# A change to a kernel

A Trainium2 kernel in raw Bass. Each change is traced through the code before it is run; then its result is given, and at the end why.

## The inputs

The reference program's inputs, by name, type and shape:

~~~text
x: float32 [4096, 128]
adj: float32 [4096, 4096]
L0_gnn_x2: float32 [4096, 128]
L0_gnn_eps1: float32 [1]
L0_gnn_eps2: float32 [1]
L0_gnn_W1: float32 [3, 128, 128]
L0_gnn_b1: float32 [3, 128]
L0_gnn_W2: float32 [3, 128, 128]
L0_gnn_b2: float32 [3, 128]
L0_gnn_Wm: float32 [128, 256]
L0_gnn_bm: float32 [128]
L1_gnn_W: float32 [128, 128]
L1_gnn_b: float32 [128]
~~~

## The kernel

This version passes the check below. Parts that the changes do not touch are left out, as marked.

~~~python
from contextlib import ExitStack
import concourse.bass as bass
from concourse import mybir
F32 = mybir.dt.float32
F32R = mybir.dt.float32r
ALU = mybir.AluOpType
ACT = mybir.ActivationFunctionType
P = 128
N = 4096
QUARTERS = 4
QW = N // QUARTERS
KB = QW // P
HB = KB // 2
JB = N // P
PAIRS = JB // 2
CW = 512
CH = QW // CW
M = 2 * CH
LAYERS = 3
RAW = 4
RAW2 = 4
SPLIT = 4
SPLIT2 = SPLIT + 2
LN_EPS = 1e-5
LAST = QUARTERS - 1
QUADS = tuple((0, 1, LAST * 2 + c) + tuple(m for m in range(2, JB // 4) if m != LAST * 2 + c) for c in range(CH))
HALF_UNITS = JB // CH
TW = CW // 2
# ... lines 29 to 31 left out
W2_AT = W1_AT + LAYERS * P
WM_AT = W2_AT + LAYERS * P
WO_AT = WM_AT + 2 * P
BM_AT = WO_AT + P
BO_AT = BM_AT + P
# ... lines 37 to 43 stand in the diff
PE_PROJECT = 1
PE_WARM = 8
AHEAD_OF_PE = (SPLIT, SPLIT2)
ACT_EVACUATE = (2, 2)
ACT_RELU = ({k + SPLIT: l for k, l in PE_DENSE[0].items()}, {7: 0, 9: 1, 10: 2})
DVE_RESIDUAL = (PE_MERGE[0] + SPLIT, PE_MERGE[1] + SPLIT)
STATISTICS = (2, 2)
TB = 32
GROUPS = P // TB
DVE_AGGREGATE = tuple(k + 1 + KB // s for k, s in zip(DVE_RESIDUAL, STATISTICS))
# ... lines 54 to 63 stand in the diff
NORM_BLOCKS = (2, 2)
ACT_ROUND_Y = tuple(k + 1 for k in DVE_MAKE_Y)
DVE_SPLIT_Y = tuple(k + 2 for k in DVE_MAKE_Y)
DVE_SECOND_BASE = DVE_SPLIT_Y[:2] + (JB + 26, 2 * JB + 28)
AHEAD = 3
AHEAD2 = 5
DVE_RESIDUAL2 = PE_PROJECT + SPLIT2
# ... lines 71 to 77 left out
X_PIECE_START = [2 * P * P * sum(k1 - k0 for _, k0, k1 in X_PIECES[:i]) for i in range(len(X_PIECES))]
FIRST_TILE = [(0, 0, 0), (0, 0, 2), (0, 1, 0), (0, 1, 2), (0, 0, 1), (1, 0, 0),
              (1, 1, 0), (1, 0, 1), (0, 1, 1), (1, 1, 1), (1, 0, 2), (1, 1, 2)]
SECOND_TILE = [(b, c, k) for c in range(CH) for b in range(2) for k in (0, 2)]
SECOND_TILE += [(b, c, 1) for c in range(CH) for b in range(2)]
WOVEN = 3 * KB
# ... lines 84 to 90 stand in the diff
        def sem(name):
            return ctx.enter_context(nc.semaphore(name))
        x1hi = sb("x1hi", [P, QUARTERS, QW], F32R)
        x1lo = sb("x1lo", [P, QUARTERS, QW], F32R)
        with ExitStack() as first_use:
            x2s = first_use.enter_context(nc.sbuf_tensor("x2s", [P, QUARTERS, 2, QW], F32R))
            hlo = first_use.enter_context(nc.sbuf_tensor("hlo", [P, M, CW], F32R))
        raw2 = sb("raw2", [P, RAW2, 2, QW])
        yt = sb("yt", [P, KB, P])
        outn = sb("outn", [P, QW])
        with ExitStack() as first_layer:
            rowsum = first_layer.enter_context(nc.sbuf_tensor("rowsum", [P, QW], F32))
            turned = first_layer.enter_context(nc.sbuf_tensor("turned", [P, QW], F32))
        alo_extra = sb("alo_extra", [P, SPLIT2 - SPLIT, QW], F32R)
        x2hi, x2lo = x2s[:, :, 0, :], x2s[:, :, 1, :]
        xn = sb("xn", [P, QUARTERS, QW])
# ... lines 107 to 113 stand in the diff
        ahi = sb("ahi", [P, SPLIT, QW], F32R)
        alo = sb("alo", [P, SPLIT, QW], F32R)
        hhi = sb("hhi", [P, M, CW], F32R)
        xb = sb("xb", [P, KB, P])
        z = sb("z", [P, KB, P])
        whi = sb("whi", [P, WM_AT], F32R)
        wlo = sb("wlo", [P, WM_AT], F32R)
        identity = sb("identity", [P, P])
        blank = sb("blank", [P, P])
        par = sb("par", [P, PARAMS])
        partial = sb("partial", [P, QW // TB])
        regrouped = sb("regrouped", [P, GROUPS, QW // TB])
        together = sb("together", [P, QW // TB])
        own = sb("own", [P, QW // TB])
        my_group = sb("my_group", [P, QW // TB])
# ... lines 129 to 145 left out
        ps = [ctx.enter_context(nc.psum_tensor(f"ps{i}", [P, CW], F32)) for i in range(M)]
        pd = ctx.enter_context(nc.psum_tensor("pd", [P, M, CW], F32))
        merged = pd[:, 0:2, :].rearrange("p c (k d) -> p (c k) d", d=P)
        merged_last = lambda k: pd[:, 1 + max(k + 1 - TAIL[2][0], 0), (k % 4) * P:(k % 4 + 1) * P] if k >= HB else merged[:, k, :]
# ... lines 150 to 154 left out
        even_in = [None] + [sem(f"even_in{p}") for p in range(1, RAW)]
        raw_in = [sem(f"raw_in{i}") for i in range(RAW)]
        raw2_in = [sem(f"raw2_in{i}") for i in range(RAW2)]
        unit_in = [sem(f"unit_in{i}") for i in range(RAW + RAW2)]
# ... lines 159 to 166 left out
        block_used = sem("block_used")
        ax_done = sem("ax_done")
        h_ready = sem("h_ready")
        hhi_ready = sem("hhi_ready")
# ... lines 171 to 176 stand in the diff
        partial_ready = sem("partial_ready")
        scratch_written = sem("scratch_written")
        regrouped_in = sem("regrouped_in")
        together_ready = sem("together_ready")
# ... lines 181 to 183 left out
        z_ready = sem("z_ready")
# ... lines 185 to 192 left out
        xn_ready = sem("xn_ready")
# ... lines 194 to 209 left out
        const_step = sem("const_step")
        const_ready = sem("const_ready")
        warm_ready = sem("warm_ready")
        blank_ready = sem("blank_ready")
# ... lines 214 to 219 stand in the diff
            at = X_PIECE_START[i]
            if i == 0:
                return x12[at:at + P * 2 * (k1 - k0) * P].rearrange("(t p w) -> t p w", p=P, t=2)
            return x12[at:at + P * 2 * (k1 - k0) * P].rearrange("(p t w) -> p t w", p=P, t=2)
        def wait(eng, s, value):
            if not isinstance(value, int) or value > 0:
                eng.wait_ge(s, value)
# ... lines 227 to 235 left out
        def raw_tile(layer, n):
            p = n // 2
            if layer == 0:
                return raw[:, p % RAW, n % 2, :]
            p = SLOT1[p % (RAW + RAW2)]
            return raw[:, p, n % 2, :] if p < RAW else raw2[:, p - RAW, n % 2, :]
        def wait_raw1(eng, q, n):
            s, turn = SLOT1[n // 2 % (RAW + RAW2)], n // 2 // (RAW + RAW2)
            per_quarter = 16 * PAIRS // (RAW + RAW2)
            if s < RAW:
                eng.wait_ge(raw_in[s], q * per_quarter + 16 * (QUARTERS * PAIRS // RAW + turn + 1))
            else:
                eng.wait_ge(raw2_in[s - RAW], q * per_quarter + 16 * (turn + 1))
# ... lines 249 to 271 left out
        def used_ahead(layer, q, n):
            at = q * JB + (layer * QUARTERS * JB + n + 1)
# ... lines 274 to 286 left out
        def _(sp):
            def load_x(i):
                q, k0, k1 = X_PIECES[i]
                if q == 2:
                    sp.wait_ge(x_split, 2 * 3)
                if q == 3:
                    sp.wait_ge(x_split, 2 * 5)
                place = 2 * (q % 2)
                sp.dma_start(xn[:, place:place + 2, k0 * P:k1 * P], x_piece(i)).then_inc(x_in[i], 16)
            _, k0, k1 = X_PIECES[0]
            for c in range(CH):
                sp.dma_start(raw[:, 0, 0, c * CW:(c + 1) * CW], head[c]).then_inc(half_in[c], 16)
                if c == CH - 1:
                    sp.dma_start(xn[:, 1, k0 * P:k1 * P], x_piece(0)[1]).then_inc(x2_in, 16)
            sp.dma_start(raw[:, 0, 1], early[0]).then_inc(raw_in[0], 16)
            load_x(1)
            for p in range(1, RAW):
                sp.dma_start(raw[:, p, 0], early[2 * p - 1]).then_inc(even_in[p], 16)
                sp.dma_start(raw[:, p, 1], early[2 * p]).then_inc(raw_in[p], 16)
# ... lines 306 to 309 left out
            sp.dma_start(par[:, :], params).then_inc(params_in, 16)
            def load(dst, p):
                src = a_t[p] if isinstance(p, int) else a_t[bass.ds(p, 1)].rearrange("o p t i -> (o p) t i")
                return sp.dma_start(dst, src)
            def load0(g, s):
                sp.wait_ge(raw_used, g * RAW + (s + 1 - RAW))
                load(raw[:, s], g * RAW + s).then_inc(raw_in[s], 16)
            def load2(g):
                sp.wait_ge(block_used, (QUARTERS - 1) * JB + (g + 1) * KB)
                load(raw2[:, g], SLOT1.index(RAW + g)).then_inc(raw2_in[g], 16)
            def spread_partial(q):
                sp.wait_ge(partial_ready, q + 1)
                sp.dma_start(scratch, partial[:, :]).then_inc(scratch_written, 16)
            def gather_partial(q):
                sp.wait_ge(scratch_written, q * 16 + 16)
                source = scratch.rearrange("(g r) b -> r g b", g=GROUPS)
                for to in range(GROUPS):
                    sp.dma_start(regrouped[to * TB:(to + 1) * TB, :, :], source).then_inc(regrouped_in, 16)
            def load_base(q):
                if q is not 0:
# ... lines 330 to 335 stand in the diff
                for i in range(count):
                    for s in range(RAW):
# ... lines 338 to 343 stand in the diff
                        load_base(q)
            for g in (1, 2):
                for s in range(RAW):
                    load0(g, s)
                load_x(4 + g)
            for s in range(RAW):
                load0(3, s)
            load_base(0)
            with sp.Fori(1, QUARTERS - 1) as q:
# ... lines 353 to 355 left out
            for s in range(RAW):
# ... lines 357 to 361 left out
            for s in range(RAW):
                sp.wait_ge(raw_used, groups * RAW + s + 1 - RAW)
# ... lines 364 to 368 left out
            def load1(g, i):
                s = SLOT1[i]
                sp.wait_ge(lo_ready, g * (2 * (RAW + RAW2)) + (QUARTERS * JB + 2 * (i + 1 - RAW - RAW2)))
# ... lines 372 to 388 left out
            for m in range(PAIRS):
# ... lines 390 to 392 left out
                sp.wait_ge(lo_ready, QUARTERS * JB + 2 * (LAST * PAIRS + m + 1 - RAW - RAW2))
                dst, landed = (raw[:, s], raw_in[s]) if s < RAW else (raw2[:, s - RAW], raw2_in[s - RAW])
                for r, done in enumerate((unit_in[i], landed)):
                    sp.dma_start(dst[:, r, :].rearrange("p (t w) -> p t w", w=CW),
                                 a_t[pair + r][:, :, c * CW:(c + 1) * CW]).then_inc(done, 16)
            for g, (k0, k1) in enumerate(TAIL):
                sp.wait_ge(tail_ready[g], 1)
                sp.dma_start(out[LAST][:, k0 * P:k1 * P], outn[:, k0 * P:k1 * P]).then_inc(tail_written, 16)
            sp.wait_ge(tail_written, 16 * len(TAIL))
        @block.tensor
        def _(pe):
            def products(q, layer, n, stationary, first_wait, place=None):
                pq, pn = place or (q, n)
                at = pq * JB + (layer * QUARTERS * JB + pn + 1)
# ... lines 407 to 420 left out
                if not (first or second):
                    wait(pe, hi_ready, at)
                lo_seen = first or second
                for b, c, k in order:
                    if k == 1 and not lo_seen:
                        wait(pe, lo_ready, at)
# ... lines 427 to 442 left out
                    mm = pe.matmul(ps[bank + (CH * (q % 2) if layer else 0)][:, :], block_of(w, n), a[c],
                                   start=(n == 0 and k == 0), stop=(n == JB - 1 and k == 1))
                    if n == JB - 1 and k == 1 and (b, c) != banks[-1]:
                        mm.then_inc(ay_done if layer else ax_done, 1)
                mm.then_inc(block_used, 1)
# ... lines 448 to 457 stand in the diff
                        mm = pe.matmul(pd[:, m, :], w[:, at:at + P], a[:, m, :], start=(k == 0),
                                       stop=(k == len(passes) - 1))
                    mm.then_inc(dense_done, 1)
            def merge(q):
                wait(pe, h_ready, q * (4 * M) + 4 * M)
                for k in range(KB):
                    for b in range(2):
                        mm = pe.matmul(merged[:, k, :], h[:, CH * b + k // 4, (k % 4) * P:(k % 4 + 1) * P],
                                       par[:, WM_AT + b * P:WM_AT + (b + 1) * P],
# ... lines 467 to 479 stand in the diff
                    if before is not None:
                        wait(pe, h_ready, before * (4 * M) + (bank + 1))
                for n in range(JB):
                    if before is None and n and n in X_PIECE_AT:
# ... lines 484 to 490 stand in the diff
                for k in blocks:
                    to, first = (merged_last(k), blocks[0]) if q is LAST else (merged[:, k, :], k - k % 4)
                    mm = pe.matmul(to, h[:, k // 4, (k % 4) * P:(k % 4 + 1) * P],
                                   par[:, WO_AT:WO_AT + P], start=(k == first),
                                   stop=(k % 4 == 3 or k == blocks[-1]), skip_group_check=True)
                mm.then_inc(project_done, 1)
            def unit_products(n, cols, open_bank, bank, opens, closes):
                c, j = unit(n)
                hi, lo = ring_hi(1, LAST, n), ring_lo(1, LAST, n)
                for t in range(2):
                    at = slice(t * CW + cols.start, t * CW + cols.stop)
                    for k, (w, a) in enumerate(((x1hi, hi), (x1lo, hi), (x1hi, lo))):
                        if open_bank and t == 0 and k == 2:
                            pe.wait_ge(lo_ready, (QUARTERS + LAST) * JB + n + 1)
                        mm = pe.matmul(bank, block_of(w, j + t), a[:, at], start=(n == opens and t == 0 and k == 0),
                                       stop=(n == closes and t == 1 and k == 2), skip_group_check=True)
                return mm
            def last_quarter():
                for n in range(JB - SPLIT):
# ... lines 510 to 513 left out
                    mm = unit_products(n, slice(0, CW), True, ps[CH + c][:, :], c * HALF_UNITS, (c + 1) * HALF_UNITS - 1)
                    mm.then_inc(block_used, 1)
# ... lines 516 to 519 left out
                for half in range(2):
                    for n in range(JB - SPLIT, JB):
                        if half == 0:
                            pe.wait_ge(hi_ready, (QUARTERS + LAST) * JB + n + 1)
                        mm = unit_products(n, slice(half * TW, (half + 1) * TW), half == 0, ps[(3, 0)[half]][:, 0:TW],
                                           (None, JB - SPLIT)[half], JB - 1)
                        if half:
                            mm.then_inc(block_used, 1)
                            if n == JB - SPLIT:
                                project(LAST, 2, range(*TAIL[1]))
                    if half == 0:
                        mm.then_inc(ay_done, 1)
            def layer1_first():
                for p in range(2 * JB):
# ... lines 534 to 536 left out
                    products(q, 1, n, ((x1hi, x1lo),),
                             lambda bank: pe.wait_ge(h_ready, LAST * 4 * M + CH * q + bank + 1), divmod(p, JB))
                    if p < JB:
                        mlp_step(LAST, p, 1)
                    if p == FIRST_ENDS + 1 + PE_PROJECT:
                        project(0)
            def layer1_quarter(q, before):
                for n in range(JB):
                    products(q, 1, n, ((x1hi, x1lo),),
                             lambda bank: pe.wait_ge(ay_copied, (q - 2) * CH + (bank + 1)))
                    if n == PE_PROJECT:
                        project(before)
            pe.wait_ge(blank_ready, 1)
            for k in range(PE_WARM):
                pe.matmul(pd[:, 3, 0:P], blank[:, :], blank[:, :], start=True, stop=True)
            layer0_quarter(0, None)
# ... lines 553 to 560 stand in the diff
            last_quarter()
            for i, k in enumerate(range(*TAIL[2])):
                pe.wait_ge(ay_added, i + 1)
                project(LAST, 3, (k,))
        @block.scalar
        def _(act):
            def round_x(i, pair=(0, 1)):
                q, k0, k1 = X_PIECES[i]
                act.wait_ge(x_in[i] if i else x2_in, 16)
                for b in pair:
                    act.activation(x_hi_parts[b][:, q, k0 * P:k1 * P], xn[:, 2 * (q % 2) + b, k0 * P:k1 * P],
                                   ACT.Copy).then_inc(x_hi, 1)
            def round_a(q, layer, n):
                p = n // 2
                if layer == 0:
                    start = isinstance(q, int) and q == 0 and p < RAW
                    if start and n < 2:
                        for c in range(CH):
# ... lines 579 to 582 left out
                            act.activation(ahi[:, n, c * CW:(c + 1) * CW], raw[:, 0, n, c * CW:(c + 1) * CW],
                                           ACT.Copy).then_inc((hi_half, hi_ready)[c], 1)
# ... lines 585 to 589 left out
                    elif n % 2 == 0 or start:
                        act.wait_ge(raw_in[p % RAW], q * (16 * PAIRS // RAW) + 16 * (p // RAW + 1))
# ... lines 592 to 599 left out
                        if n // KB == q:
                            act.wait_ge(identity_added, identities(q, n))
                if layer == 1 and q == 0 and n == SPLIT2 - 1:
                    act.wait_ge(turned_ready, QUARTERS)
# ... lines 604 to 610 stand in the diff
                    if m < M - 1:
                        wait(act, ax_done, q * (M - 1) + (m + 1))
                    else:
# ... lines 614 to 626 stand in the diff
                                       bias=par[:, at:at + 1]).then_inc(hhi_ready, 1)
            def normalise(done, dst, ready, blocks):
                wait(act, norm_ready, done)
                for k in blocks:
                    i = act.activation(dst(k), z[:, k, :], ACT.Identity,
# ... lines 632 to 646 stand in the diff
                elif at <= n < at + KB // size:
                    if isinstance(q, int):
                        to = lambda k: xn[:, q, k * P:(k + 1) * P]
                    else:
                        to = lambda k: xn[:, bass.ds(q, 1), k * P:(k + 1) * P].rearrange("p o d -> p (o d)")
                    normalise(q + 1, to, xn_ready, range(size * (n - at), size * (n - at + 1)))
            def last_y(blocks):
# ... lines 654 to 656 left out
                for k in blocks:
                    i = act.activation(yt[:, k, :], z[:, k, :], ACT.Identity,
                                       scale=y_scale[:, k:k + 1], bias=y_shift[:, k:k + 1])
                if k == KB - 1:
                    i.then_inc(yt_ready, 1)
            def round_y(g):
                act.wait_ge(yt_ready, g + 1)
                act.wait_ge(block_used, (QUARTERS - 1) * JB + KB * (g + 1))
                act.activation(x1hi[:, g, :], yt[:, :, :].rearrange("p k d -> p (k d)"),
                               ACT.Copy).then_inc(yhi_ready, 1)
            def copy_ay(q):
                for c in range(CH):
# ... lines 669 to 672 left out
                    act.activation(h[:, c, :], ps[c + CH * (q % 2)][:, :], ACT.Copy).then_inc(ay_copied, 1)
            def square(q, blocks):
# ... lines 675 to 677 left out
                for k in blocks:
                    act.activation(outn[:, k * P:(k + 1) * P], z[:, k, :], ACT.Square, bias=nmean[:, k:k + 1],
                                   accum_out=squares[:, k:k + 1]).then_inc(squares_ready, 1)
            to_outn = lambda k: outn[:, k * P:(k + 1) * P]
# ... lines 682 to 685 left out
            def store(q):
                wait(act, out_ready, q * 2 + 2)
                act.dma_start(out[q], outn[:, :]).then_inc(out_written, 16)
            def layer0_quarter(q, before):
# ... lines 690 to 696 stand in the diff
                        round_y(ACT_ROUND_Y.index(n))
            def quarter_done(q, n):
                if n == ACT_COPY_AY:
                    copy_ay(q)
# ... lines 701 to 706 left out
            def layer1_first():
                for p in range(2 * JB):
                    round_a(p // JB, 1, p % JB)
                    if p < JB:
                        mlp_step(LAST, p, 1)
                    if p == ACT_ROUND_Y[LAST]:
                        round_y(LAST)
                    if ACT_NORM_LAST <= p < ACT_NORM_LAST + KB:
                        normalise(QUARTERS, lambda k: xn[:, LAST, k * P:(k + 1) * P], xn_ready, (p - ACT_NORM_LAST,))
                    quarter_done(0, p - FIRST_ENDS - 1)
            def layer1_quarter(q, before):
                for n in range(JB):
                    round_a(q, 1, n)
                    if before == 1:
                        quarter_done(0, n + 2 * JB - FIRST_ENDS - 1)
                    quarter_done(before, n)
                    if q == LAST and n == HALF_UNITS + SPLIT2 - 1:
                        act.wait_ge(block_used, (QUARTERS + LAST) * JB + HALF_UNITS)
                        act.activation(h[:, 0, :], ps[2][:, :], ACT.Copy).then_inc(ay_copied, 1)
            _, k0, k1 = X_PIECES[0]
            act.dma_start(xn[:, 0, k0 * P:k1 * P], x_piece(0)[0]).then_inc(x_in[0], 16)
            layer0_quarter(0, None)
# ... lines 729 to 734 stand in the diff
            layer1_first()
            for q in range(2, QUARTERS):
                layer1_quarter(q, q - 1)
            act.wait_ge(ay_done, LAST + 1)
            act.activation(h[:, 1, 0:TW], ps[3][:, 0:TW], ACT.Copy).then_inc(ay_copied, 1)
            act.activation(h[:, 1, TW:CW], ps[3][:, TW:CW], ACT.Copy).then_inc(ay_copied, 1)
            act.wait_ge(out_written, 16 * LAST)
            for g in range(2):
                act.wait_ge(norm_ready, 2 * QUARTERS + g)
                for k in range(*TAIL[g]):
                    i = act.activation(to_outn(k), z[:, k, :], ACT.Identity,
                                       scale=rstd[:, k:k + 1], bias=nshift[:, k:k + 1])
                i.then_inc(tail_ready[g], 1)
        @block.vector
        def _(dve):
            def split_x(i, pair=(0, 1)):
                q, k0, k1 = X_PIECES[i]
                for b in pair:
# ... lines 753 to 756 left out
                    dve.tensor_tensor(x_lo_parts[b][:, q, k0 * P:k1 * P], xn[:, 2 * (q % 2) + b, k0 * P:k1 * P],
                                      as_f32(x_hi_parts[b][:, q, k0 * P:k1 * P]), ALU.subtract).then_inc(x_split, 1)
            def split_a(q, layer, n):
                if layer == 0 and n < 2 and isinstance(q, int) and q == 0:
                    for c in range(CH):
                        dve.wait_ge((hi_half, hi_ready)[c], n + 1)
                        dve.tensor_tensor(alo[:, n, c * CW:(c + 1) * CW], raw[:, 0, n, c * CW:(c + 1) * CW],
                                          as_f32(ahi[:, n, c * CW:(c + 1) * CW]),
                                          ALU.subtract).then_inc((lo_half, lo_ready)[c], 1)
# ... lines 766 to 769 left out
                dve.tensor_tensor(ring_lo(layer, q, n), raw_tile(layer, n),
                                  as_f32(ring_hi(layer, q, n)), ALU.subtract).then_inc(lo_ready, 1)
            def sum_rows(q, n):
                tile = raw_tile(0, n)
                if n == 1:
                    wait(dve, raw_used, q * PAIRS)
                    dve.tensor_tensor(rowsum[:, :], raw[:, 0, 0, :], tile, ALU.add).then_inc(raw_used, 1)
                elif n % 2 == 0 and n:
                    wait(dve, raw_used, q * PAIRS + n // 2)
                    dve.tensor_tensor(rowsum[:, :], rowsum[:, :], tile, ALU.add).then_inc(rowsum_step, 1)
                elif n % 2:
                    wait(dve, rowsum_step, q * (PAIRS - 1) + n // 2)
                    to = rowsum_all if n == JB - 1 else rowsum
                    dve.tensor_tensor(to[:, :], rowsum[:, :], tile, ALU.add).then_inc(raw_used, 1)
# ... lines 784 to 790 stand in the diff
                wait(dve, xb_in, q * 16 + 16)
# ... lines 792 to 800 stand in the diff
            def add_turned(q):
                wait(dve, turned_ready, q + 1)
                lines = (outn if q is LAST else turned)[:, :].rearrange("p (b r) -> p b r", r=TB)
                dve.tensor_reduce(partial[:, :], lines,
                                  mybir.AxisListType.X, ALU.add).then_inc(partial_ready, 1)
            def degrees(q):
                wait(dve, regrouped_in, (q + 1) * (16 * GROUPS))
                dve.tensor_reduce(together[:, :], regrouped[:, :, :].rearrange("p g b -> p b g"),
                                  mybir.AxisListType.X, ALU.add).then_inc(together_ready, 1)
# ... lines 810 to 812 left out
                dve.tensor_reduce(degree[:, :], own[:, :].rearrange("p (k g) -> p k g", g=GROUPS),
                                  mybir.AxisListType.X, ALU.add).then_inc(degree_ready, 1)
                wait(dve, degree_ready, q + 1)
                dve.tensor_scalar(degc[:, :], degree[:, :], 1.0, TINY, ALU.add, ALU.max).then_inc(deg_ready, 1)
                dve.tensor_scalar(degpos[:, :], degree[:, :], 1.0, 0.0, ALU.add, ALU.is_gt).then_inc(deg_ready, 1)
            def degree_factors(q):
                wait(dve, degpow_ready, q + 1)
                wait(dve, deg_ready, q * 2 + 2)
                to = dall[:, q, :] if isinstance(q, int) else dall[:, bass.ds(q, 1), :].rearrange("p o k -> p (o k)")
                dve.tensor_tensor(to, degpow[:, :], degpos[:, :], ALU.mult).then_inc(d_ready, 1)
            def statistics(done, blocks):
                if blocks[0] == 0:
                    wait(dve, z_ready, done)
# ... lines 826 to 829 left out
            def aggregate(blocks=range(KB), last=None):
                for k in blocks:
                    i = dve.bn_aggr(mv[:, k, :], stats[:, k, :])
                    if k == (blocks[-1] if last is None else last):
                        i.then_inc(stats_ready, 1)
            def variances(aggregated, r=slice(0, KB)):
                wait(dve, stats_ready, aggregated)
                dve.tensor_scalar(vareps[:, r], mv[:, r, 1], LN_EPS, None, ALU.add).then_inc(var_ready, 1)
            def shifts(done, r=slice(0, KB)):
# ... lines 839 to 873 stand in the diff
                        dve.wait_ge(norm_ready, QUARTERS)
                        dve.tensor_tensor(y_scale[:, :], rstd[:, :], dall[:, LAST, :], ALU.mult).then_inc(y_scales_ready, 1)
                        dve.tensor_tensor(y_shift[:, :], nshift[:, :], dall[:, LAST, :], ALU.mult).then_inc(y_scales_ready, 1)
            def make_y(g):
                dve.wait_ge(xn_ready, 2 * (g + 1))
# ... lines 879 to 881 left out
                else:
                    dve.wait_ge(dense_done, (QUARTERS - 1) * LAYERS * M)
                d = dall[:, g, :].rearrange("p (k o) -> p k o", o=1).to_broadcast([P, KB, P])
                dve.tensor_tensor(yt[:, :, :], quarter(xn, g), d, ALU.mult).then_inc(yt_ready, 1)
            def split_y(g):
                dve.wait_ge(yhi_ready, g + 1)
                dve.tensor_tensor(quarter(x1lo, g), yt[:, :, :], as_f32(quarter(x1hi, g)),
                                  ALU.subtract).then_inc(y_ready, 1)
            def second_base(g):
                dve.tensor_tensor(quarter(xn, g), quarter(xn, g), bias_rows(BO_AT), ALU.add).then_inc(base_ready, 1)
# ... lines 892 to 899 left out
            def add_identity(q, n):
# ... lines 901 to 903 left out
                dve.tensor_tensor(square, square, identity[:, :], ALU.add).then_inc(identity_added, 1)
            def add_identities_last(n):
                wait_unit(dve, n)
                for at in squares_of(n):
                    square = raw_tile(1, n)[:, at:at + P]
                    dve.tensor_tensor(square, square, identity[:, :], ALU.add).then_inc(identity_added, 1)
            def residual2(q, k):
                if k == 0:
                    dve.wait_ge(project_done, q + 1)
                    dve.wait_ge(base_ready, q + 1)
                    dve.wait_ge(xn_ready, 2 * QUARTERS)
                    wait(dve, out_ready, q * 2)
                i = dve.scalar_tensor_tensor(out=z[:, k, :], in0=merged[:, k, :], scalar=dall[:, q, k:k + 1],
                                             in1=xn[:, q, k * P:(k + 1) * P], op0=ALU.mult, op1=ALU.add,
                                             accum_out=zsum[:, k:k + 1])
                if k == KB - 1:
                    i.then_inc(z_ready, 1)
            def finish_step(q, n):
                if 0 <= n - DVE_RESIDUAL2 < KB:
                    residual2(q, n - DVE_RESIDUAL2)
                if n == DVE_STATISTICS2:
                    wait(dve, z_ready, q + (QUARTERS + 1))
                    dve.tensor_scalar(nmean[:, :], zsum[:, :], -1.0 / P, None, ALU.mult).then_inc(nmean_ready, 1)
                if n == DVE_VARIANCE2:
                    wait(dve, squares_ready, (q + 1) * KB)
                    dve.tensor_scalar(vareps[:, :], squares[:, :], 1.0 / P, LN_EPS,
                                      ALU.mult, ALU.add).then_inc(var_ready, 1)
                if n == DVE_SHIFT2:
                    wait(dve, rstd_ready, q + (QUARTERS + 1))
                    wait(dve, nmean_ready, q + 1)
# ... lines 934 to 947 stand in the diff
                        y_step(n, range(QUARTERS - 1))
                        if n >= JB - KB:
                            add_identity(0, n + KB - JB)
            def layer1_first():
                for p in range(2 * JB):
                    split_a(p // JB, 1, p % JB)
                    if p < JB:
                        mlp_step(LAST, p, 1)
# ... lines 956 to 965 left out
            def layer1_quarter(q, before):
                for n in range(JB):
                    split_a(q, 1, n)
                    if before == 1:
                        finish_step(0, n + 2 * JB - FIRST_ENDS - 1)
                    finish_step(before, n)
# ... lines 972 to 985 left out
            layer0_quarter(0, None)
            dve.wait_ge(const_ready, 2 + GROUPS)
            dve.wait_ge(params_in, 16)
# ... lines 989 to 994 stand in the diff
            layer1_first()
            for q in range(2, QUARTERS):
                layer1_quarter(q, q - 1)
            dve.wait_ge(base_ready, QUARTERS)
            dve.wait_ge(xn_ready, 2 * QUARTERS)
            dve.wait_ge(out_ready, LAST * 2)
            for g, (k0, k1) in enumerate(TAIL):
                if g == 2:
                    dve.wait_ge(ay_copied, LAST * CH + 3)
                    dve.wait_ge(block_used, 2 * QUARTERS * JB)
                    for k in range(k0, k1):
                        at = (k - HB) * P
                        dve.tensor_tensor(h[:, 1, at:at + P], ps[0][:, at - TW:at - TW + P], h[:, 1, at:at + P],
                                          ALU.add).then_inc(ay_added, 1)
                    shifts(2 * QUARTERS + 1, slice(*TAIL[1]))
                for k in range(k0, k1):
                    if k == k0 or g == 2:
                        dve.wait_ge(project_done, LAST + 1 + g + (k - k0))
                    i = dve.scalar_tensor_tensor(out=z[:, k, :], in0=merged_last(k), scalar=dall[:, LAST, k:k + 1],
                                                 in1=xn[:, LAST, k * P:(k + 1) * P], op0=ALU.mult, op1=ALU.add)
                i.then_inc(z_ready, 1)
                dve.wait_ge(z_ready, QUARTERS + LAST + 1 + g)
# ... lines 1017 to 1030 left out
        def _(pool):
# ... lines 1032 to 1046 left out
            for g in range(GROUPS):
                pool.memset(of_group[g * TB:(g + 1) * TB, :, g], 1.0).then_inc(const_ready, 1)
            pool.wait_ge(const_ready, 2 + GROUPS)
# ... lines 1050 to 1059 left out
def kernel(**inputs):
# ... lines 1061 to 1064 left out
    a = x["adj"].reshape(QUARTERS, P, KB, QUARTERS, P, KB // 2, 2)
    a_t = np.ascontiguousarray(a.transpose(0, 3, 5, 4, 6, 2, 1)).reshape(QUARTERS * PAIRS, P, 2, QW)
    def layers(w):
        return w.transpose(2, 0, 1).reshape(P, LAYERS * P)
    rows = lambda v: np.broadcast_to(v.reshape(1, -1), (P, v.size))
    params = np.ascontiguousarray(np.concatenate([
        layers(x["L0_gnn_W1"]), layers(x["L0_gnn_W2"]),
# ... lines 1072 to 1077 stand in the diff
    x12 = np.stack([x["x"].reshape(QUARTERS, P, QW), x["L0_gnn_x2"].reshape(QUARTERS, P, QW)], axis=2)
    arrays = {
        "a_t": a_t,
        "head": head,
        "early": early,
        "x12": np.concatenate([(x12[q].transpose(1, 0, 2) if i == 0 else x12[q])[:, :, k0 * P:k1 * P].reshape(-1)
                               for i, (q, k0, k1) in enumerate(X_PIECES)]),
        "rows": np.ascontiguousarray(x["x"].reshape(QUARTERS, P, QW)),
        "params": params,
    }
    nc = bacc.Bacc("TRN2", target_bir_lowering=False, num_devices=1)
# ... lines 1089 to 1094 stand in the diff
~~~

## The check

Each version is built for the chip and then run in the instruction-level simulator with its race detector on. The run must end, and the outputs must be finite and agree with the reference within bounds. A version can fail by a data race, a semaphore race, a deadlock, NaN or inf, wrong values, a read of memory that it has not written, or a refusal by the build. The simulator fills memory that was never written with NaN and refuses most reads of bytes that still belong to an earlier tile.

## Change 1, to the kernel above

~~~diff
--- before.py
+++ after.py
@@ -37,7 +37,8 @@
 B1_AT = BO_AT + P
 B2_AT = B1_AT + LAYERS
 EPS_AT = B2_AT + LAYERS
-PARAMS = EPS_AT + 2
+BMC_AT = EPS_AT + 2
+PARAMS = BMC_AT + 1
 PE_DENSE = ({3: 0, 5: 1, 8: 2}, {4: 0, 6: 1, 8: 2})
 PE_MERGE = (10, 10)
 DVE_SPLIT_H = {3: (0, 0), 4: (0, 2), 5: (1, 0), 6: (1, 2), 8: (2, 0), 9: (2, 2)}
@@ -54,10 +55,16 @@
 DVE_DEGREES = (DVE_RESIDUAL[0] + 1, 13)
 DVE_FACTORS = (DVE_AGGREGATE[0] + 2, 16)
 ACT_NORM_LAST = 32
+PE_MERGE_ACROSS = 11
+ACT_MERGED = PE_MERGE_ACROSS + SPLIT
+DVE_MERGED = ACT_MERGED + 1
+DVE_RESIDUAL_ACROSS = 22
+STATISTICS_ACROSS = 4
+DVE_AGGREGATE_ACROSS = DVE_RESIDUAL_ACROSS + 1 + KB // STATISTICS_ACROSS
+ACT_NORM_ACROSS = DVE_AGGREGATE_ACROSS + 3
 DVE_TURN = (5, 2)
 DVE_BASE = 10
 DVE_BASE_LAST = 25
-DVE_SHIFT = tuple(k + 2 for k in DVE_AGGREGATE)
 ACT_NORM = (22, 24)
 ACT_COPY_AY = 3
 DVE_MAKE_Y = (KB + 4, 2 * KB + 4, 3 * KB + 3, 27)
@@ -84,7 +91,7 @@
 FIRST_ENDS = JB + KB - 1
 SLOT1 = (4, 5, 0, 1, 6, 2, 3, 7)
 X_AFTER = {1: 1, 3: 2, 5: 3, 8: 4, 13: 5, 20: 6}
-def build(nc, a_t, head, early, x12, rows, params, scratch, out):
+def build(nc, a_t, head, early, x12, rows, params, scratch, scratch_merged, out):
     with ExitStack() as ctx:
         def sb(name, shape, dt=F32):
             return ctx.enter_context(nc.sbuf_tensor(name, shape, dt))
@@ -107,7 +114,11 @@
         raw = sb("raw", [P, RAW, 2, QW])
         with ExitStack() as until_turned:
             rowsum_all = until_turned.enter_context(nc.sbuf_tensor("rowsum_all", [P, QW], F32))
-        ahi_extra = [sb(f"ahi_extra{i}", [P, QW], F32R) for i in range(SPLIT2 - SPLIT)]
+        ahi_extra = [sb("ahi_extra0", [P, QW], F32R)]
+        with ExitStack() as first_merges:
+            wmhi = first_merges.enter_context(nc.sbuf_tensor("wmhi", [P, 2 * P], F32R))
+            wmlo = first_merges.enter_context(nc.sbuf_tensor("wmlo", [P, 2 * P], F32R))
+        ahi_extra.append(sb("ahi_extra1", [P, QW], F32R))
         with ExitStack() as whole:
             h = whole.enter_context(nc.sbuf_tensor("h", [P, M, CW], F32))
         h_rest = sb("h_rest", [P, M, CW], F32R)
@@ -171,6 +182,12 @@
         hlo_ready = sem("hlo_ready")
         dense_done = sem("dense_done")
         merge_done = sem("merge_done")
+        merged_out = sem("merged_out")
+        merged_turned = sem("merged_turned")
+        merged_spread = sem("merged_spread")
+        merged_in = sem("merged_in")
+        wmhi_ready = sem("wmhi_ready")
+        wmlo_ready = sem("wmlo_ready")
         xb_in = sem("xb_in")
         xb_ready = sem("xb_ready")
         turned_ready = sem("turned_ready")
@@ -214,6 +231,7 @@
         gain_ready = sem("gain_ready")
         whi_ready = sem("whi_ready")
         wlo_ready = sem("wlo_ready")
+        splits_ahead = lambda q: (LAST * LAYERS + LAST - 1) * M if q is LAST else q * ((LAYERS + 1) * M)
         as_f32 = lambda ap: ap.bitcast(F32)
         def x_piece(i):
             _, k0, k1 = X_PIECES[i]
@@ -330,6 +348,15 @@
                     sp.wait_ge(z_ready, q)
                 src = rows[q] if isinstance(q, int) else rows[bass.ds(q, 1)].rearrange("o p w -> (o p) w")
                 sp.dma_start(xb[:, :, :], src.rearrange("p (k d) -> p k d", d=P)).then_inc(xb_in, 16)
+            def spread_merged(q):
+                sp.wait_ge(merged_turned, q + 1)
+                sp.dma_start(scratch_merged, turned[:, :]).then_inc(merged_spread, 16)
+            def gather_merged(q):
+                sp.wait_ge(merged_spread, q * 16 + 16)
+                source = scratch_merged.rearrange("(a r) (k b s) -> b r k a s", a=GROUPS, b=GROUPS, s=TB)
+                for b in range(GROUPS):
+                    to = h[b * TB:(b + 1) * TB, CH:M, :].rearrange("p c (k a s) -> p (c k) a s", a=GROUPS, s=TB)
+                    sp.dma_start(to, source[b]).then_inc(merged_in, 16)
             groups = QUARTERS * PAIRS // RAW
             per_quarter = PAIRS // RAW
             def load_quarter(q, count):
@@ -338,6 +365,10 @@
                         load0(q * per_quarter + i, s)
                         if i == 2 and s == 0:
                             gather_partial(q - 1)
+                        if q is not LAST and i == 2 and s == RAW - 1:
+                            spread_merged(q - 1)
+                        if q is not LAST and i == 3 and s == 0:
+                            gather_merged(q - 1)
                     if i == 1:
                         spread_partial(q - 1)
                     if i == 3:
@@ -448,10 +479,10 @@
             def dense(q, l, plan):
                 for m in range(M):
                     if plan == 0:
-                        wait(pe, hlo_ready, q * (LAYERS * M) + (M * l + m + 1))
+                        wait(pe, hlo_ready, splits_ahead(q) + (M * l + m + 1))
                         passes = ((whi, hhi), (whi, hlo), (wlo, hhi))
                     else:
-                        wait(pe, hlo_ready, q * (LAYERS * M) + (M * l + m + 1))
+                        wait(pe, hlo_ready, splits_ahead(q) + (M * l + m + 1))
                         passes = ((whi, hhi), (whi, h_rest), (wlo, hhi))
                     at = (W1_AT, W2_AT)[m // CH] + l * P
                     for k, (w, a) in enumerate(passes):
@@ -467,13 +498,23 @@
                                        start=(k % 4 == 0 and b == 0), stop=(k % 4 == 3 and b == 1),
                                        skip_group_check=True)
                 mm.then_inc(merge_done, 1)
-            def mlp_step(q, n, plan):
+            def merge_across(q):
+                for c in range(CH):
+                    for b in range(2):
+                        wait(pe, hlo_ready, splits_ahead(q) + (M * LAYERS + CH * b + c + 1))
+                        for w, a in ((wmhi, hhi), (wmhi, hlo), (wmlo, hhi)):
+                            mm = pe.matmul(pd[:, c, :], w[:, b * P:(b + 1) * P], a[:, CH * b + c, :],
+                                           start=(b == 0 and w is wmhi and a is hhi), stop=(b == 1 and w is wmlo))
+                mm.then_inc(merge_done, 1)
+            def mlp_step(q, n, plan, turned=False):
                 if n in PE_DENSE[plan]:
                     if n == min(PE_DENSE[plan]):
                         wait(pe, raw_used, q * PAIRS + PAIRS)
                         wait(pe, z_ready, q)
                     dense(q, PE_DENSE[plan][n], plan)
-                if n == PE_MERGE[plan]:
+                if turned and n == PE_MERGE_ACROSS:
+                    merge_across(q)
+                if not turned and n == PE_MERGE[plan]:
                     merge(q)
             def layer0_quarter(q, before):
                 def empty(bank):
@@ -484,7 +525,7 @@
                         pe.wait_ge(x_split, 2 * X_PIECE_AT[n] + 2)
                     products(q, 0, n, ((x1hi, x1lo), (x2hi, x2lo)), empty)
                     if before is not None:
-                        mlp_step(before, n, 0)
+                        mlp_step(before, n, 0, q is not LAST)
             def project(q, chunks=CH, blocks=range(KB)):
                 wait(pe, ay_copied, q * CH + chunks)
                 pe.wait_ge(z_ready, q + QUARTERS)
@@ -553,8 +594,10 @@
             pe.wait_ge(const_ready, 2 + GROUPS)
             pe.wait_ge(params_in, 16)
             pe.wait_ge(wlo_ready, 1)
-            with pe.Fori(1, QUARTERS) as q:
+            pe.wait_ge(wmlo_ready, 1)
+            with pe.Fori(1, QUARTERS - 1) as q:
                 layer0_quarter(q, q - 1)
+            layer0_quarter(LAST, LAST - 1)
             layer1_first()
             for q in range(2, QUARTERS - 1):
                 layer1_quarter(q, q - 1)
@@ -604,7 +647,7 @@
                 wait(act, block_used, used_ahead(layer, q, n))
                 act.activation(ring_hi(layer, q, n), raw_tile(layer, n), ACT.Copy).then_inc(hi_ready, 1)
             def round_h(q, l, m):
-                wait(act, h_ready, q * (4 * M) + (M * l + m + 1))
+                wait(act, h_ready, q * ((LAYERS + 1) * M) + (M * l + m + 1))
                 act.activation(hhi[:, m, :], h[:, m, :], ACT.Copy).then_inc(hhi_ready, 1)
             def evacuate(q):
                 for m in range(M):
@@ -614,13 +657,13 @@
                         wait(act, block_used, q * JB + JB)
                     act.activation(h[:, m, :], ps[m][:, :], ACT.Identity,
                                    scale=gain[:, m // CH:m // CH + 1]).then_inc(h_ready, 1)
-            def relu(q, l, plan):
+            def relu(q, l, plan, turned):
                 for m in range(M):
                     wait(act, dense_done, q * (LAYERS * M) + (M * l + m + 1))
                     at = (B1_AT, B2_AT)[m // CH] + l
                     act.activation(h[:, m, :], pd[:, m, :], ACT.Relu,
                                    bias=par[:, at:at + 1]).then_inc(h_ready, 1)
-                    if plan == 0 and l < LAYERS - 1:
+                    if plan == 0 and (turned or l < LAYERS - 1):
                         round_h(q, l + 1, m)
                     if plan == 1 and l < LAYERS - 1:
                         act.activation(hhi[:, m, :], pd[:, m, :], ACT.Relu,
@@ -632,15 +675,22 @@
                                        scale=rstd[:, k:k + 1], bias=nshift[:, k:k + 1])
                     if k % HB == HB - 1:
                         i.then_inc(ready, 1)
-            def mlp_step(q, n, plan):
+            def merged_to_sbuf(q):
+                wait(act, merge_done, q + 1)
+                for c in range(CH):
+                    act.activation(h[:, c, :], pd[:, c, :], ACT.Identity,
+                                   bias=par[:, BMC_AT:BMC_AT + 1]).then_inc(merged_out, 1)
+            def mlp_step(q, n, plan, turned=False):
                 if n == ACT_EVACUATE[plan]:
                     evacuate(q)
                 if n in (ACT_EVACUATE[plan] + 1, ACT_EVACUATE[plan] + 2):
                     for m in range(CH):
                         round_h(q, 0, CH * (n - ACT_EVACUATE[plan] - 1) + m)
                 if n in ACT_RELU[plan]:
-                    relu(q, ACT_RELU[plan][n], plan)
-                at, size = ACT_NORM[plan], NORM_BLOCKS[plan]
+                    relu(q, ACT_RELU[plan][n], plan, turned)
+                if turned and n == ACT_MERGED:
+                    merged_to_sbuf(q)
+                at, size = ACT_NORM_ACROSS if turned else ACT_NORM[plan], NORM_BLOCKS[plan]
                 if plan == 1:
                     if at <= n < at + KB // size:
                         last_y(range(size * (n - at), size * (n - at + 1)))
@@ -690,7 +740,7 @@
                 for n in range(JB):
                     round_a(q, 0, n)
                     if before is not None:
-                        mlp_step(before, n, 0)
+                        mlp_step(before, n, 0, q is not LAST)
                     elif n in X_AFTER:
                         round_x(X_AFTER[n])
                     if q is QUARTERS - 1 and n in ACT_ROUND_Y[:QUARTERS - 1]:
@@ -729,6 +779,7 @@
             act.wait_ge(params_in, 16)
             act.wait_ge(gain_ready, 1)
             act.activation(whi[:, :], par[:, 0:WM_AT], ACT.Copy).then_inc(whi_ready, 1)
+            act.activation(wmhi[:, :], par[:, WM_AT:WO_AT], ACT.Copy).then_inc(wmhi_ready, 1)
             with act.Fori(1, QUARTERS - 1) as q:
                 layer0_quarter(q, q - 1)
             layer0_quarter(QUARTERS - 1, QUARTERS - 2)
@@ -784,7 +835,7 @@
             def split_h(q, l, m, plan):
                 if plan == 1:
                     wait(dve, h_ready, q * (4 * M) + (M * l + m + 1))
-                wait(dve, hhi_ready, q * (LAYERS * M) + (M * l + m + 1))
+                wait(dve, hhi_ready, splits_ahead(q) + (M * l + m + 1))
                 dve.tensor_tensor((hlo, h_rest)[plan][:, m, :], h[:, m, :], as_f32(hhi[:, m, :]),
                                   ALU.subtract).then_inc(hlo_ready, 1)
             def residual_bias(q):
@@ -792,9 +843,18 @@
                 dve.tensor_tensor(xb[:, :, :], xb[:, :, :], bias_rows(BM_AT), ALU.add).then_inc(xb_ready, 1)
             def residual(q):
                 wait(dve, merge_done, q + 1)
-                wait(dve, xb_ready, q + 1)
+                wait(dve, xb_ready, q - 1)
                 wait(dve, xn_ready, q * 2)
                 dve.tensor_tensor(z[:, :, :], merged, xb[:, :, :], ALU.add).then_inc(z_ready, 1)
+            def turn_merged(q):
+                wait(dve, merged_out, q * CH + CH)
+                dve.transpose(turned[:, :], h[:, 0:CH, :].rearrange("p c w -> p (c w)")).then_inc(merged_turned, 1)
+            def residual_across(q):
+                wait(dve, merged_in, (q + 1) * (16 * GROUPS))
+                wait(dve, xb_in, q * 16 + 16)
+                wait(dve, xn_ready, q * 2)
+                dve.tensor_tensor(z[:, :, :], h[:, CH:M, :].rearrange("p c (k d) -> p (c k) d", d=P), xb[:, :, :],
+                                  ALU.add).then_inc(z_ready, 1)
             def turn_rowsums(q):
                 wait(dve, raw_used, q * PAIRS + PAIRS)
                 dve.transpose((outn if q is LAST else turned)[:, :], rowsum_all[:, :]).then_inc(turned_ready, 1)
@@ -839,35 +899,44 @@
                 wait(dve, rstd_ready, done)
                 dve.scalar_tensor_tensor(out=nshift[:, r], in0=mv[:, r, 0], scalar=-1.0, in1=rstd[:, r],
                                          op0=ALU.mult, op1=ALU.mult).then_inc(norm_ready, 1)
-            def mlp_step(q, n, plan):
+            def mlp_step(q, n, plan, turned=False):
                 if plan == 0:
                     if n in (ACT_EVACUATE[0] + 1, ACT_EVACUATE[0] + 2):
                         for m in range(CH):
                             split_h(q, 0, CH * (n - ACT_EVACUATE[0] - 1) + m, 0)
-                if plan == 0 and n in ACT_RELU[0] and ACT_RELU[0][n] < LAYERS - 1:
+                if plan == 0 and n in ACT_RELU[0] and (turned or ACT_RELU[0][n] < LAYERS - 1):
                     for m in range(M):
                         split_h(q, ACT_RELU[0][n] + 1, m, 0)
                 if n == DVE_TURN[plan]:
                     turn_rowsums(q)
                 if n == DVE_TURN[plan] + 1 - plan:
                     add_turned(q)
-                if plan == 0 and n == DVE_BASE:
+                if plan == 0 and not turned and n == DVE_BASE:
                     residual_bias(q)
+                if turned and n == DVE_MERGED:
+                    turn_merged(q)
                 at, size = DVE_RESIDUAL[plan] + 1, STATISTICS[plan]
+                aggregated = DVE_AGGREGATE[plan]
+                if turned:
+                    at, size = DVE_RESIDUAL_ACROSS + 1, STATISTICS_ACROSS
+                    aggregated = DVE_AGGREGATE_ACROSS
                 if n == at - 1:
-                    residual(q)
+                    if turned:
+                        residual_across(q)
+                    else:
+                        residual(q)
                 if n == DVE_DEGREES[plan]:
                     degrees(q)
                 if at <= n < at + KB // size:
                     statistics(q + 1, range(size * (n - at), size * (n - at + 1)))
-                if n == DVE_AGGREGATE[plan]:
+                if n == aggregated:
                     if plan == 1:
                         statistics_taken((q + 1) * KB)
                     aggregate()
                     variances(q + 1)
                 if n == DVE_FACTORS[plan]:
                     degree_factors(q)
-                if n == DVE_SHIFT[plan]:
+                if n == aggregated + 2:
                     shifts(q + 1)
                     if plan == 1:
                         dve.wait_ge(d_ready, QUARTERS)
@@ -934,14 +1003,14 @@
                     dve.tensor_tensor(nshift[:, :], nmean[:, :], rstd[:, :], ALU.mult).then_inc(norm_ready, 1)
             def layer0_quarter(q, before):
                 for n in range(JB):
-                    if before is not None and n == DVE_AGGREGATE[0]:
+                    if before is not None and n == (DVE_AGGREGATE[0] if q is LAST else DVE_AGGREGATE_ACROSS):
                         statistics_taken(before * KB + KB)
                     split_a(q, 0, n)
                     if before is None and n in X_AFTER:
                         split_x(X_AFTER[n])
                     sum_rows(q, n)
                     if before is not None:
-                        mlp_step(before, n, 0)
+                        mlp_step(before, n, 0, q is not LAST)
                     if q is QUARTERS - 1:
                         if n == DVE_BASE_LAST:
                             residual_bias(q)
@@ -989,6 +1058,8 @@
             dve.tensor_scalar(gain[:, :], par[:, EPS_AT:EPS_AT + 2], 1.0, 1.0, ALU.add, ALU.add).then_inc(gain_ready, 1)
             dve.wait_ge(whi_ready, 1)
             dve.tensor_tensor(wlo[:, :], par[:, 0:WM_AT], as_f32(whi[:, :]), ALU.subtract).then_inc(wlo_ready, 1)
+            dve.wait_ge(wmhi_ready, 1)
+            dve.tensor_tensor(wmlo[:, :], par[:, WM_AT:WO_AT], as_f32(wmhi[:, :]), ALU.subtract).then_inc(wmlo_ready, 1)
             with dve.Fori(1, QUARTERS - 1) as q:
                 layer0_quarter(q, q - 1)
             layer0_quarter(QUARTERS - 1, QUARTERS - 2)
@@ -1072,6 +1143,7 @@
         x["L0_gnn_Wm"].reshape(P, 2, P).transpose(2, 1, 0).reshape(P, 2 * P),
         x["L1_gnn_W"].T, rows(x["L0_gnn_bm"]), rows(x["L1_gnn_b"]),
         x["L0_gnn_b1"].T, x["L0_gnn_b2"].T, rows(x["L0_gnn_eps1"]), rows(x["L0_gnn_eps2"]),
+        x["L0_gnn_bm"].reshape(P, 1),
     ], axis=1))
     head = np.ascontiguousarray(a_t[0][:, 0].reshape(P, CH, CW).transpose(1, 0, 2))
     early = np.ascontiguousarray(a_t[:RAW].transpose(0, 2, 1, 3).reshape(2 * RAW, P, QW)[1:])
@@ -1089,6 +1161,7 @@
     aps = [nc.dram_tensor(k, v.shape, F32, kind="ExternalInput").ap() for k, v in arrays.items()]
     scratch = nc.dram_tensor("scratch", (P, QW // TB), F32).ap()
     out = nc.dram_tensor("out", (QUARTERS, P, QW), F32, kind="ExternalOutput").ap()
-    build(nc, *aps, scratch, out)
+    scratch_merged = nc.dram_tensor("scratch_merged", (P, QW), F32).ap()
+    build(nc, *aps, scratch, scratch_merged, out)
     r = run_bass_kernel_spmd(nc, [arrays], core_ids=[0])
     return r.results[0]["out"].reshape(_OUT)
~~~

### Trace

1. The diff, hunk by hunk.
- Constants: `BMC_AT` gives `par` one more column. `PE_MERGE_ACROSS`=11, `ACT_MERGED`=15, `DVE_MERGED`=16, `DVE_RESIDUAL_ACROSS`=22, `DVE_AGGREGATE_ACROSS`=22+1+2=25, `ACT_NORM_ACROSS`=28. `DVE_SHIFT` goes.
- Tensors and semaphores: `wmhi`, `wmlo` (1 KiB each per partition) share the place of `ahi_extra1`; six new semaphores; `splits_ahead`.
- SP: `spread_merged`, `gather_merged` through DRAM `scratch_merged`.
- PE: `dense` waits, `merge_across` into `pd` banks 0 and 1, the last layer-0 quarter peeled from the Fori.
- ACT: a fourth `round_h`, `merged_to_sbuf`, later normalise.
- DVE: a fourth `split_h`, `turn_merged`, `residual_across`, the `xb_ready` count, `wmlo`.
- Host: the `bm` column and the `scratch_merged` tensor.

2. Counts of `hhi_ready` and `hlo_ready`. Which quarters take the new path? `q is not LAST` is true for a loop register (q=1, 2, so before=0, 1) and false for the peeled call, before=2. Turned quarters round l=0..3, 16 increments; quarter 2 makes 12. `splits_ahead`: 0, 16, 32 for 0, 1, 2; for LAST (9+2)*4=44=16+16+12. The last trip of quarter 1 waits 16+12+4=32, exactly all its increments. `h_ready` stays 4+12=16 per quarter, and `round_h(q,3,m)` waits q*16+13+m, met by `relu` of l=2 for that m. The counts agree.

3. Does the fourth split overwrite operands still being read? `relu` waits `dense_done` for m before writing h, then hhi[:, m]; `dense` for m reads only column m of hhi and hlo. DVE writes hlo only after `hhi_ready`. That orders both writes.

4. Can PE step 11 deadlock? `merge_across` needs DVE's split at step 12, which follows ACT step 12. ACT's rounding of block 12 in a ring of 4 needs block 8 used, and its relu of l=2 needs the `dense` PE issues after block 8. Neither needs PE past 11. ACT step 15 needs block 11 used, then `merge_done`, which PE issues right after it. No cycle.

5. Matmul legality and flags. `pe.matmul(pd[:, c, :], w[:, b*P:(b+1)*P], a[:, CH*b+c, :]` has F32R operands, 128 stationary columns, 512 moving columns and one bank. `start` is true only for b=0 with `wmhi`, `hhi`; `stop` for b=1 with `wmlo`. The Trainium skill's PSUM page says the first matmul of a group clears the bank's bits; the two c groups have separate banks and run one after the other. Before these writes, `relu` has read pd banks 0 and 1 for l=2, since the `hlo_ready` wait descends from those reads. After them, ACT reads the banks, and the next quarter's `dense` waits `z_ready`, which descends from `merged_out`. Closed.

6. Data layout. PE gives X[d, node], node = k*128+b*32+r. The 32x32 blockwise transpose, the only kind VectorE has by the skill's Vector page, gives turned[a*32+r, k*128+b*32+s] = X[a*32+s, k*128+b*32+r]. `source` is "(a r) (k b s) -> b r k a s"; `to` is h[b*32+r, k, a*32+s]. So the node is k*128+b*32+r and the feature a*32+s: the full transpose. Shapes are [32, 8, 4, 32] on both sides, and (c k) merges since 4*128=512. The partition is dim 0 on the SBUF side.

7. Is the bias lost or doubled? `merged_to_sbuf` adds `par[:, BMC_AT]`, and feature is the partition there. `residual_across` adds raw `xb`; `residual_bias` is skipped when turned. For quarter 2, `residual_bias` runs once at step 10, and `xb_ready` must be q-1=1; for LAST the second call satisfies 2. Consistent.

8. SP order. Per quarter i=0..3. Pair 11 (i=2, s=3) waits for pair 7, DVE step 15. `spread_merged` then waits for DVE step 16, whose pair 8 is already loaded. Pair 12 needs pair 8 used, step 17. `gather_merged` waits q*16+16 on `merged_spread`. DVE stops at step 22 needing only pair 11, and the gathers need nothing of DVE beyond step 17. Pair 15 needs step 23, after the residual. `load_base(q)` waits `z_ready` q, from step 22. No cycle. `merged_in` gains 64 per quarter, and the wait is (q+1)*64, the full total; the next quarter's gathers come after that wait by way of `merged_turned`.

9. Hazards on `turned`, `h` and `scratch_merged`. Does `turn_merged` overwrite what `add_turned` reads? At step 15 `degrees` waits `regrouped_in`, which descends from `partial_ready`, so the read has completed before step 16. The next `turn_rowsums` follows the `merged_in` wait, hence the spread's completion; likewise the next write of `scratch_merged`. The gather into h[:, 2:4] follows `merged_turned`, which descends from every `hlo_ready`, so readers are finished. Next `evacuate` writes h after ACT has waited `norm_ready`, which descends from `residual_across`. Closed.

10. Shared space. `ahi_extra1` is written only in layer 1 at n=5; ACT has waited `merge_done` for both uses of `wmhi` and `wmlo`, and `wmlo_ready` precedes those. `alo_extra` lies over `turned`, whose last new use is before=1. `yt` and `outn` lie over `hlo`: `make_y` waits 36 `dense_done`, later than both turned merges on PE. `wmhi` is written from `par` after `params_in`, `wmlo` after `wmhi_ready`, and PE waits `wmlo_ready`. `par` grows by 4 bytes, too little to sum.

11. Late statistics. Blocks 0-3 at 23, 4-7 at 24, aggregate at 25, shifts at 27, normalise at 28..31, inside 32 steps, so two `xn_ready` increments fall within the quarter. Could `degree_factors` at 21 now stall, since variances moved from 19 to 25? The engine making `degpow_ready` is in omitted lines. If it took variances first, DVE would hang; but plan 1 has factors at 16 and variances at 19 in passing code, which needs the degrees first there. The printed lines suggest the same order for every quarter.

12. Builder question: the gather's APs have four dims where other printed DMAs have three. The Trainium skill does not forbid it, and runs of 32 floats are contiguous. This remains a small doubt.

13. Forecast. No fault is found. The riskiest access is the gather writing h[:, 2:4], closed by `merged_turned` before it and `wait(dve, merged_in, (q + 1) * (16 * GROUPS))` after it. Residual doubts are the four-dim DMA and the omitted Pool order. A pass is expected.

Verdict before the run: it passes the check (chance of passing: 79 in 100).

### Result

The version passed the check.

## Why change 1 passed

A near version read memory that it had not written, or went out of bounds:

~~~text
RuntimeError: Attempt to read data for sbuf tensor wmhi (id: 11) accessed memory that's potentially conflicting with
  - hlo (line 104, 
~~~

From that version to this one:

~~~diff
--- before.py
+++ after.py
@@ -104,7 +104,4 @@
             hlo = first_use.enter_context(nc.sbuf_tensor("hlo", [P, M, CW], F32R))
         raw2 = sb("raw2", [P, RAW2, 2, QW])
-        with ExitStack() as first_merges:
-            wmhi = first_merges.enter_context(nc.sbuf_tensor("wmhi", [P, 2 * P], F32R))
-            wmlo = first_merges.enter_context(nc.sbuf_tensor("wmlo", [P, 2 * P], F32R))
         yt = sb("yt", [P, KB, P])
         outn = sb("outn", [P, QW])
@@ -118,5 +115,9 @@
         with ExitStack() as until_turned:
             rowsum_all = until_turned.enter_context(nc.sbuf_tensor("rowsum_all", [P, QW], F32))
-        ahi_extra = [sb(f"ahi_extra{i}", [P, QW], F32R) for i in range(SPLIT2 - SPLIT)]
+        ahi_extra = [sb("ahi_extra0", [P, QW], F32R)]
+        with ExitStack() as first_merges:
+            wmhi = first_merges.enter_context(nc.sbuf_tensor("wmhi", [P, 2 * P], F32R))
+            wmlo = first_merges.enter_context(nc.sbuf_tensor("wmlo", [P, 2 * P], F32R))
+        ahi_extra.append(sb("ahi_extra1", [P, QW], F32R))
         with ExitStack() as whole:
             h = whole.enter_context(nc.sbuf_tensor("h", [P, M, CW], F32))
@@ -350,5 +351,5 @@
             def spread_merged(q):
                 sp.wait_ge(merged_turned, q + 1)
-                sp.dma_start(scratch_merged, outn[:, :]).then_inc(merged_spread, 16)
+                sp.dma_start(scratch_merged, turned[:, :]).then_inc(merged_spread, 16)
             def gather_merged(q):
                 sp.wait_ge(merged_spread, q * 16 + 16)
@@ -848,5 +849,5 @@
             def turn_merged(q):
                 wait(dve, merged_out, q * CH + CH)
-                dve.transpose(outn[:, :], h[:, 0:CH, :].rearrange("p c w -> p (c w)")).then_inc(merged_turned, 1)
+                dve.transpose(turned[:, :], h[:, 0:CH, :].rearrange("p c w -> p (c w)")).then_inc(merged_turned, 1)
             def residual_across(q):
                 wait(dve, merged_in, (q + 1) * (16 * GROUPS))
~~~

The easiest thing to break was where `wmhi` and `wmlo` live. Both are written once, before the quarter loop, and read by `merge_across` in two quarters, so nothing else may write their bytes until the second merge.

In the near version they followed `raw2`. `x2s` is 4·2·1024·4 = 32 KiB per partition and `raw2` is the same size, so the two 1 KiB weights fell on the first 2 KiB of `hlo`, its column m=0. In the turned quarters `split_h` rewrites that column for every dense layer and again before the merge. The message names this pair, `wmhi` against `hlo`. The reader is likely a merge matmul; the message does not name the instruction.

Here the block `first_merges` stands between `ahi_extra0` and `ahi_extra.append(...)`, so the 2 KiB lie under the 4 KiB `ahi_extra1`, a layer 1 buffer. ACT runs `wait(act, merge_done, q + 1)` for q=0 and q=1 in layer 0, before any layer 1 rounding. Matmuls complete in order, by the Trainium skill's TensorE page, so both merges have finished reading. At the front, `pe.wait_ge(wmlo_ready, 1)` covers both weights, since `wmlo` is made from `wmhi`.

The rule that bytes belong to their latest writer comes from the check and the message.

The trace in hindsight. Step 10 decided it: it names `ahi_extra1` as the shared place and `merge_done` as the order. It says little of why that place is safer than the one over `hlo`.

Its words "written only in layer 1 at n=5" name the wrong step: by the left-out body of `ring_hi`, slot 4 is `ahi_extra1`, first written at n=4, and slot 5 is `ahi_extra0`. The printed wait at `n == SPLIT2 - 1` is on `turned_ready`, which guards `rowsum_all`, and that lies under `ahi_extra0`. The conclusion needs only "layer 1".

The recounted numbers hold: `splits_ahead` 0, 16, 32, 44; the last merge wait 16+12+4 = 32; statistics at 23 and 24, aggregate 25, normalise 28 to 31.

The pass settles for the checker the four-dimension gather of step 12 and the omitted Pool order of step 11, which was a guess. On a chip both are not run.

To carry over. When new long-lived constants are put into memory shared by nested allocation blocks, add up the offsets to find the buffer beneath, and check that its first write waits for the constants' last read.
